# A change to a kernel

A Trainium2 kernel in Tile for eight cores. Each change is traced through the code before it is run; then its result is given, and at the end why.

## The inputs

From the reference program:

~~~python
kernel_name = 'mk_prb_d1_jaxref_r4_b561d4'
_drawn_inputs = setup_float32
def setup_float32(seed: int=0):
    np.random.seed(seed)
    _w = jnp.asarray
    def _L0_attn_setup():
        import jax, jax.numpy as jnp
        import numpy as np
        D_MODEL = 512
        NUM_HEADS = 16
        DK = D_MODEL // NUM_HEADS
        key = jax.random.key(0)
        kx, kq, kk, kv, ko = jax.random.split(key, 5)
        s = 1.0 / np.sqrt(D_MODEL)
        return {'x': jax.random.normal(kx, (4, 512, D_MODEL), dtype=jnp.float32), 'Wq': jax.random.normal(kq, (D_MODEL, D_MODEL), dtype=jnp.float32) * s, 'Wk': jax.random.normal(kk, (D_MODEL, D_MODEL), dtype=jnp.float32) * s, 'Wv': jax.random.normal(kv, (D_MODEL, D_MODEL), dtype=jnp.float32) * s, 'Wo': jax.random.normal(ko, (D_MODEL, D_MODEL), dtype=jnp.float32) * s}
    _L0_attn_in = _L0_attn_setup()
    def _L0_ffn_setup():
        import jax, jax.numpy as jnp
        import numpy as np
        B, S, H, I = (1, 64, 512, 1536)
        def _quantized_matmul(x, w, scale):
            wq = w.astype(jnp.float8_e4m3fn).astype(x.dtype)
            y = jnp.einsum('bsi,io->bso', x, wq)
            return y * scale
        key = jax.random.key(0)
        ks = jax.random.split(key, 7)
        return {'x': jax.random.normal(ks[0], (B, S, H), dtype=jnp.float32), 'gate_w': jax.random.normal(ks[1], (H, I), dtype=jnp.float32) * 0.02, 'up_w': jax.random.normal(ks[2], (H, I), dtype=jnp.float32) * 0.02, 'down_w': jax.random.normal(ks[3], (I, H), dtype=jnp.float32) * 0.02, 'gate_scale': jax.random.uniform(ks[4], (I,), dtype=jnp.float32, minval=0.5, maxval=1.5), 'up_scale': jax.random.uniform(ks[5], (I,), dtype=jnp.float32, minval=0.5, maxval=1.5), 'down_scale': jax.random.uniform(ks[6], (H,), dtype=jnp.float32, minval=0.5, maxval=1.5)}
    _L0_ffn_in = _L0_ffn_setup()
    _d = {'L0_attn_x': _L0_attn_in['x'], 'L0_attn_Wq': _L0_attn_in['Wq'], 'L0_attn_Wk': _L0_attn_in['Wk'], 'L0_attn_Wv': _L0_attn_in['Wv'], 'L0_attn_Wo': _L0_attn_in['Wo'], 'L0_ffn_gate_w': _L0_ffn_in['gate_w'], 'L0_ffn_up_w': _L0_ffn_in['up_w'], 'L0_ffn_down_w': _L0_ffn_in['down_w'], 'L0_ffn_gate_scale': _L0_ffn_in['gate_scale'], 'L0_ffn_up_scale': _L0_ffn_in['up_scale'], 'L0_ffn_down_scale': _L0_ffn_in['down_scale']}
    _x0 = _d['L0_attn_x']
    _d['L0_attn_x'] = jax.random.normal(jax.random.fold_in(jax.random.key(0), 1), (4, 1024, 512), dtype=_x0.dtype)
    del _x0
    return _d
def setup_float32(seed=0):
    import zlib
    import numpy as np
    out = dict(_drawn_inputs(seed))
    spreads = {}
    factors = {}
    for name, (base, spread) in spreads.items():
        noise = np.random.default_rng([zlib.crc32(name.encode()), seed]).standard_normal(out[name].shape)
        drawn = base * np.exp(spread * noise) if base else spread * noise
        out[name] = jnp.asarray(drawn.astype(out[name].dtype))
    for name, factor in factors.items():
        out[name] = (out[name] * factor).astype(out[name].dtype)
    return out
def setup_inputs():
    return {k: jnp.asarray(v).astype(jnp.bfloat16) for k, v in setup_float32(0).items()}
~~~

## The kernel

This version passes the check below.

~~~python
import contextlib
from concourse import mybir
import concourse.bass as bass
from concourse.masks import make_identity
from concourse.libnrt import PhysicalAddress, get_dma_mask_from_physical, logical_to_physical_core_id
BF = mybir.dt.bfloat16
F32 = mybir.dt.float32
I16 = mybir.dt.int16
I32 = mybir.dt.int32
AX = mybir.AxisListType
ALU = mybir.AluOpType
ACT = mybir.ActivationFunctionType
GROUPS = [list(range(8))]
def input_shard_spec():
    return {
        "L0_attn_x": (("core_a", "core_b"), None, None),
        "L0_attn_Wq": ("hbm", None),
        "L0_attn_Wk": ("hbm", None),
        "L0_attn_Wv": ("hbm", None),
        "L0_ffn_gate_w": (("core_a", "core_b"), "hbm"),
        "L0_ffn_up_w": (("core_a", "core_b"), "hbm"),
        "L0_ffn_down_w": (("core_a", "core_b"), "hbm"),
        "L0_ffn_gate_scale": ("hbm",),
        "L0_ffn_up_scale": ("hbm",),
        "L0_ffn_down_scale": ("hbm",),
    }
FULL = {0: [[(0, 0, 0, 512)], [(1, 128, 0, 384), (3, 384, 384, 128)]],
        1: [[(k, 0, 0, 512)] for k in range(5)] + [[(5, 128, 0, 384), (7, 384, 384, 128)]]}
def rounds_of(c):
    own = [[(g, *e) for e in rnd] for g in range(2) for rnd in FULL[c]]
    both = [[(g, 4 * c + 2, 256, 256 * g, 256) for g in range(2)]]
    at = len(own) if c == 0 else len(FULL[c])
    return own[:at] + both + own[at:]
def phys_of(arm, r):
    return logical_to_physical_core_id(arm.logical - arm.logical % 8 + r, arm.node_id_4, trn_type="TRN2")
def route(arm, src, dst):
    return get_dma_mask_from_physical(phys_of(arm, src), phys_of(arm, dst))
def ones_in(mask):
    return bin(mask).count("1")
def kernel(tc, ins, outs):
    with tc.manual_schedule(engines=None):
        kernel_body(tc, ins, outs)
def kernel_body(tc, ins, outs):
    nc = tc.nc
    x = ins["L0_attn_x"]
    out = outs[0]
    with contextlib.ExitStack() as st:
        sb = st.enter_context(tc.tile_pool(name="sb", bufs=1))
        work = st.enter_context(tc.tile_pool(name="work", bufs=3))
        ppool = st.enter_context(tc.tile_pool(name="pp", bufs=10))
        ps = st.enter_context(tc.tile_pool(name="ps", bufs=4, space=bass.MemoryType.PSUM))
        pss = st.enter_context(tc.tile_pool(name="pss", bufs=1, space=bass.MemoryType.PSUM))
        qpool = st.enter_context(tc.tile_pool(name="qpool", bufs=1))
        early_st = contextlib.ExitStack()
        early = early_st.enter_context(tc.tile_pool(name="early", bufs=1))
        x_sb = sb.tile([128, 8, 512], BF, name="x_sb")
        wnat = {n: early.tile([128, 2, 512], BF, name=n + "n") for n in ("Wq", "Wk", "Wv")}
        def loadx(eng, t, n):
            eng.dma_start(out=x_sb[:, t:t + n, :],
                          in_=x[0, 128 * t:128 * (t + n), :].rearrange("(t p) d -> p t d", p=128))
        def loadw(eng, n):
            eng.dma_start(out=wnat[n][:], in_=ins["L0_attn_" + n][:, :].rearrange("(t p) d -> p t d", p=128))
        loadx(nc.sync, 0, 1)
        loadx(nc.scalar, 1, 1)
        loadx(nc.sync, 2, 1)
        loadx(nc.scalar, 3, 1)
        loadw(nc.sync, "Wq")
        loadw(nc.scalar, "Wk")
        loadw(nc.sync, "Wv")
        gl = early.tile([128, 768], BF, name="gl")
        ul = early.tile([128, 768], BF, name="ul")
        dl = qpool.tile([128, 3, 256], BF, name="dl")
        gsb = early.tile([128, 768], BF, name="gsb")
        usb = early.tile([128, 768], BF, name="usb")
        dsb = qpool.tile([128, 256], BF, name="dsb")
        won = early.tile([128, 4, 2, 256], BF, name="won")
        wo_v = ins["L0_attn_Wo"][:, :].rearrange("(t p) d -> p t d", p=128)
        loadx(nc.sync, 4, 2)
        loadx(nc.scalar, 6, 2)
        nc.sync.dma_start(out=gl[:], in_=ins["L0_ffn_gate_w"][:, :])
        nc.sync.dma_start(out=gsb[:], in_=ins["L0_ffn_gate_scale"][:].partition_broadcast(128))
        nc.sync.dma_start(out=ul[:], in_=ins["L0_ffn_up_w"][:, :])
        nc.sync.dma_start(out=usb[:], in_=ins["L0_ffn_up_scale"][:].partition_broadcast(128))
        nc.sync.dma_start(out=dl[:], in_=ins["L0_ffn_down_w"][:, :].rearrange("(a p) d -> p a d", p=128))
        nc.sync.dma_start(out=dsb[:], in_=ins["L0_ffn_down_scale"][:].partition_broadcast(128))
        ident = sb.tile([128, 128], BF, name="ident")
        make_identity(nc, ident[:])
        mhalf = sb.tile([128, 1], F32, name="mhalf")
        nc.gpsimd.memset(mhalf[:], -0.5)
        warm = sb.tile([128, 1], F32, name="warm")
        nc.scalar.activation(out=warm[:], in_=mhalf[:], func=ACT.Exp)
        V = sb.tile([128, 8, 8, 33], BF, name="V")
        nc.gpsimd.memset(V[:, :, :, 32:33], 1.0)
        pid = nc.partition_id()
        h = pid % 2
        nc.sync.dma_start(out=won[:, :, 0, :], in_=wo_v[:, :, bass.ds(h * 256, 256)])
        nc.sync.dma_start(out=won[:, :, 1, :], in_=wo_v[:, :, bass.ds((1 - h) * 256, 256)])
        gq = sb.tile([128, 768], BF, name="gq")
        uq = sb.tile([128, 768], BF, name="uq")
        dq = sb.tile([128, 3, 256], BF, name="dq")
        gw = sb.tile([128, 8, 768], BF, name="gw")
        uw = sb.tile([128, 8, 768], BF, name="uw")
        dw = sb.tile([128, 8, 768], BF, name="dw")
        snd = [sb.tile([128, 256], BF, name=f"snd{j}") for j in range(4)]
        rcv = [sb.tile([128, 256], BF, name=f"rcv{j}") for j in range(4)]
        osb = [sb.tile([128, 512], BF, name=f"osb{j}") for j in range(4)]
        og = [sb.tile([128, 7, 512], BF, name=f"og{j}") for j in range(4)]
        shared = [t[:] for t in (gw, uw, dw, *rcv, *og)]
        cc = st.enter_context(tc.collective(replica_groups=GROUPS, shared_outs=shared, sems=16))
        def bcast(dst, src, k):
            cc.remote_dma_broadcast_einops(dst, src, remote_sem=cc.sems[k], repeat="R p f -> S p R f")
            cc.wait_inc(cc.sems[k], 16, acquire=[dst])
        def send(arm, dst_ap, src_ap, k, dst):
            me = arm.logical % 8
            pa = PhysicalAddress.from_phys(phys_of(arm, dst))
            cc.remote_dma(dst_ap, src_ap, remote_sem=cc.sems[k], pid=pa.pnc, routing_id=pa.rid,
                          dma_engine_mask=route(arm, me, dst))
        def evac(dst, src, eng):
            if eng == "v":
                nc.vector.tensor_copy(dst, src)
            else:
                nc.scalar.copy(dst, src)
        wT = {n: sb.tile([128, 4, 256], BF, name=n + "T") for n in wnat}
        WoT = sb.tile([128, 4, 512], BF, name="WoT")
        def transpose4(dst, src, eng):
            p = ps.tile([128, 4, 128], BF, name="tp", tag="ps")
            for k in range(4):
                nc.tensor.transpose(p[:, k, :], src[:, 128 * k:128 * k + 128], ident[:])
            evac(dst, p[:], eng)
        def transpose_w(n, o, eng):
            transpose4(wT[n][:, :, 128 * o:128 * o + 128], wnat[n][:, o, :], eng)
        def transpose_wo(o, eng):
            transpose4(WoT[:, :, 128 * o:128 * o + 128], won[:, o].rearrange("p s c -> p (s c)"), eng)
        xnT = sb.tile([128, 4, 1024], BF, name="xnT")
        xown = sb.tile([128, 4, 4, 128], BF, name="xown")
        mvs, rss, xns = {}, {}, {}
        s6s, ves = {}, {}
        def ln_stats(t):
            s6s[t] = work.tile([128, 6], F32, name="s6")
            nc.vector.bn_stats(s6s[t][:], x_sb[:, t, :])
        def ln_aggr(t):
            mvs[t] = work.tile([128, 2], F32, name="mv", bufs=4)
            nc.vector.bn_aggr(mvs[t][:], s6s[t][:])
        def ln_rstd(t):
            ve = work.tile([128, 1], F32, name="ve")
            nc.vector.tensor_scalar(ve[:], mvs[t][:, 1:2], 1e-5, None, op0=ALU.add)
            rss[t] = work.tile([128, 1], F32, name="rs", bufs=4)
            nc.gpsimd.tensor_tensor(rss[t][:], ve[:], mhalf[:], op=ALU.pow)
        def ln_norm(t):
            xns[t] = early.tile([128, 512], BF, name="xn", bufs=6)
            nc.vector.tensor_scalar(xns[t][:], x_sb[:, t, :], mvs[t][:, 0:1], rss[t][:], op0=ALU.subtract, op1=ALU.mult)
        def ln_t(t, eng):
            transpose4(xnT[:, :, 128 * t:128 * t + 128], xns[t][:], eng)
        QTT = sb.tile([128, 2048], BF, name="QTT")
        KTT = sb.tile([128, 2048], BF, name="KTT")
        QT = [QTT[:, 0:1024], QTT[:, 1024:2048]]
        KT = [KTT[:, 0:1024], KTT[:, 1024:2048]]
        def qk(n, dst, g, lo, w, eng):
            p = ps.tile([128, 512], F32, name="mm", tag="ps")
            for k in range(4):
                nc.tensor.matmul(p[:, 0:w], lhsT=wT[n][:, k, 128 * g:128 * g + 128], rhs=xnT[:, k, lo:lo + w],
                                 start=(k == 0), stop=(k == 3))
            evac(dst[g][:, lo:lo + w], p[:, 0:w], eng)
        def vproj(t, eng):
            p = ps.tile([128, 256], F32, name="mmv", tag="ps")
            for k in range(4):
                nc.tensor.matmul(p[:], lhsT=xnT[:, k, 128 * t:128 * t + 128], rhs=wT["Wv"][:, k, :],
                                 start=(k == 0), stop=(k == 3))
            evac(V[:, t, :, 0:32], p[:].rearrange("p (h d) -> p h d", h=8), eng)
        MAGIC = float(1.5 * 2.0 ** 20)
        qtmp = {}
        def quant_a(src, nm):
            e = qpool.tile([128, 768], I16, name="qe")
            nc.vector.tensor_scalar(e[:], src.bitcast(I16), 0x7F80, None, op0=ALU.bitwise_and)
            qtmp[nm] = e2 = qpool.tile([128, 768], BF, name="qe2", bufs=2)
            nc.vector.tensor_scalar(e2[:], e[:].bitcast(BF), 2.0 ** -6, MAGIC, op0=ALU.max, op1=ALU.mult)
        def quant_b(src, nm, eng):
            t = qpool.tile([128, 768], F32, name="qt")
            eng.tensor_tensor(t[:], src, qtmp[nm][:], op=ALU.add)
            qtmp[nm, "r"] = r = qpool.tile([128, 768], BF, name="qr")
            eng.tensor_tensor(r[:], t[:], qtmp[nm][:], op=ALU.subtract)
        def quant_c(dst, scale, nm):
            r = qtmp[nm, "r"]
            rv = r[:].rearrange("p (a c) -> p a c", a=3) if nm == "d" else r[:]
            nc.vector.tensor_tensor(dst, rv, scale, op=ALU.mult)
        Pt = {}
        def score_round(c, rnd):
            s = pss.tile([128, 4, 512], F32, name="sc")
            for (g, kt, qo, po, w) in rnd:
                for hh in range(4):
                    r = slice(32 * hh, 32 * hh + 32)
                    nc.tensor.matmul(s[:, hh, po:po + w], lhsT=KT[g][r, 128 * kt:128 * kt + 128],
                                     rhs=QT[g][r, 512 * c + qo:512 * c + qo + w], start=True, stop=True)
            pt = ppool.tile([128, 4, 512], BF, name="pt")
            nc.scalar.activation(out=pt[:], in_=s[:], func=ACT.Exp, scale=float(32 ** -0.5))
            for (g, kt, qo, po, w) in rnd:
                if kt >= 4 * c:
                    nc.gpsimd.affine_select(out=pt[:, :, po:po + 128], in_=pt[:, :, po:po + 128],
                                            pattern=[[0, 4], [1, 128]], compare_op=ALU.is_ge, fill=0.0,
                                            base=0, channel_multiplier=-1)
                Pt[g, c, kt] = (pt, po - qo)
        RC = sb.tile([128, 2, 8, 4, 1], F32, name="RC")
        an = sb.tile([128, 8, 2, 4, 32], BF, name="an")
        anf = an[:].rearrange("p t g h d -> p (t g h) d")
        def av(g, t0):
            c = t0 // 4
            p = ps.tile([128, 2, 4, 33], F32, name="av", tag="ps")
            for b in range(2):
                t = t0 + b
                for hh in range(4):
                    for kt in range(t + 1):
                        pt, d = Pt[g, c, kt]
                        q0 = 128 * (t - 4 * c) + d
                        nc.tensor.matmul(p[:, b, hh, :], lhsT=pt[:, hh, q0:q0 + 128], rhs=V[:, kt, 4 * g + hh, :],
                                         start=(kt == 0), stop=(kt == t))
            rc = RC[:, g, t0:t0 + 2]
            nc.vector.reciprocal(rc, p[:, :, :, 32:33])
            nc.vector.tensor_tensor(an[:, t0:t0 + 2, g], p[:, :, :, 0:32], rc.to_broadcast([128, 2, 4, 32]), op=ALU.mult)
        onec = sb.tile([128, 1], BF, name="onec")
        nc.gpsimd.memset(onec[:], 1.0)
        N_SUMS = 128 * 64
        def check_sums():
            rc = RC[:].rearrange("p g t h o -> p (g t h o)")
            lo = work.tile([128, 64], F32, name="lo")
            nc.vector.tensor_scalar(lo[:], rc, 1e-30, None, op0=ALU.is_ge)
            ok = work.tile([128, 64], BF, name="ok")
            nc.vector.scalar_tensor_tensor(ok[:], rc, 1e20, lo[:], op0=ALU.is_le, op1=ALU.mult)
            return ok
        def count_sums(ok):
            p = ps.tile([1, 64], F32, name="cnt", tag="ps")
            nc.tensor.matmul(p[:], lhsT=onec[:], rhs=ok[:], start=True, stop=True)
            cnt = work.tile([1, 1], I32, name="cnti")
            with nc.allow_low_precision("a count below 2**14"):
                nc.vector.tensor_reduce(cnt[:], p[:], axis=AX.X, op=ALU.add)
            return cnt
        def attention_true_max():
            sc = float(32 ** -0.5)
            ki = ppool.tile([128, 1024], I32, name="ki", tag="pt")
            nc.gpsimd.iota(ki[:], pattern=[[1, 1024]], base=0, channel_multiplier=-1)
            kp = ppool.tile([128, 1024], F32, name="kp", tag="pt")
            nc.vector.tensor_copy(kp[:], ki[:])
            with tc.For_i(0, 2, 1, hint_engines=()) as g:
                first = work.tile([128, 1], F32, name="first")
                nc.vector.memset(first[:], 0.0)
                with tc.For_i(0, 8, 1, hint_engines=()) as t:
                    pen = ppool.tile([128, 1024], F32, name="pen", tag="pt")
                    nc.vector.tensor_scalar(pen[:], kp[:], first[:], -3.0e38, op0=ALU.is_gt, op1=ALU.mult)
                    nc.vector.tensor_scalar(first[:], first[:], 128.0, None, op0=ALU.add)
                    for hh in range(4):
                        r = slice(32 * hh, 32 * hh + 32)
                        s = pss.tile([128, 4, 512], F32, name="sc")
                        sp = s[:, 0:2, :].rearrange("p a b -> p (a b)")
                        qkh = ppool.tile([32, 1152], BF, name="qkh", tag="pt")
                        nc.vector.tensor_copy(qkh[:, 0:128], QTT[r, bass.ds(g * 1024 + t * 128, 128)])
                        nc.vector.tensor_copy(qkh[:, 128:1152], KTT[r, bass.ds(g * 1024, 1024)])
                        for c in range(2):
                            nc.tensor.matmul(s[:, c, :], lhsT=qkh[:, 0:128], rhs=qkh[:, 128 + 512 * c:640 + 512 * c],
                                             start=True, stop=True)
                        sf = ppool.tile([128, 1024], F32, name="sf", tag="pt")
                        nc.vector.tensor_tensor(sf[:], sp, pen[:], op=ALU.add)
                        nb = work.tile([128, 1], F32, name="nb")
                        nc.vector.tensor_reduce(nb[:], sf[:], axis=AX.X, op=ALU.max)
                        nc.vector.tensor_scalar(nb[:], nb[:], -sc, None, op0=ALU.mult)
                        pr = ppool.tile([128, 1024], BF, name="pr", tag="pt")
                        nc.scalar.activation(out=pr[:], in_=sf[:], func=ACT.Exp, scale=sc, bias=nb[:])
                        tp = s[:, 2, :].bitcast(BF).rearrange("p (a b) -> p a b", a=8)
                        for kt in range(8):
                            nc.tensor.transpose(tp[:, kt, :], pr[:, 128 * kt:128 * kt + 128], ident[:])
                        prT = ppool.tile([128, 8, 128], BF, name="prT", tag="pt")
                        nc.vector.tensor_copy(prT[:], tp)
                        pa = s[:, 3, 0:33]
                        for kt in range(8):
                            nc.tensor.matmul(pa.unsqueeze(1), lhsT=prT[:, kt, :], rhs=V[:, kt, bass.ds(g * 4 + hh, 1), :],
                                             start=(kt == 0), stop=(kt == 7))
                        rc = work.tile([128, 1], F32, name="rc1")
                        nc.vector.reciprocal(rc[:], pa[:, 32:33])
                        nc.vector.tensor_scalar(anf[:, bass.ds(t * 8 + g * 4 + hh, 1), :], pa[:, 0:32].unsqueeze(1), rc[:], None,
                                                op0=ALU.mult)
        keep = {}
        def exchange(j):
            p = ps.tile([128, 2, 2, 128], BF, name="tpa", tag="ps")
            for b in range(2):
                for g in range(2):
                    nc.tensor.transpose(p[:, b, g, :], an[:, 2 * j + b, g].rearrange("p h d -> p (h d)"), ident[:])
            pv = p[:].rearrange("p b g q -> p b (g q)")
            keep[j] = late.tile([128, 256], BF, name=f"keep{j}")
            nc.vector.tensor_copy(snd[j][:].unsqueeze(1), pv[:, bass.ds(1 - h, 1), :])
            nc.vector.tensor_copy(keep[j][:].unsqueeze(1), pv[:, bass.ds(h, 1), :])
        def exchange_send(js):
            for arm in tc.SwitchCoreId([mybir.EngineType.Pool], n=256):
                me = arm.logical % 8
                for j in js:
                    send(arm, rcv[j][:], snd[j][:], 3 + j, me ^ 1)
                for j in js:
                    cc.wait_inc(cc.sems[3 + j], ones_in(route(arm, me ^ 1, me)), acquire=[rcv[j][:]])
        gwv = gw[:].rearrange("p (k s) c -> p k s c", k=4)
        uwv = uw[:].rearrange("p (k s) c -> p k s c", k=4)
        dwv = dw[:].rearrange("p (r s) (a c) -> p r a s c", r=4, a=3)
        xo = xown[:].rearrange("p k j t -> p k (j t)")
        hT = []
        pgs = {}
        def take_own(k):
            nc.vector.tensor_copy(xown[:, k].unsqueeze(2),
                                  xnT[:, k, :].rearrange("p (j s t) -> p j s t", j=4, s=2)[:, :, bass.ds(h, 1), :])
        def ffn_gate(m):
            hf, cc0 = m // 6, (m % 6) * 128
            pgs[m] = pg = ps.tile([128, 512], F32, name="mmg", tag="ps")
            for k in range(4):
                nc.tensor.matmul(pg[:], lhsT=gwv[:, k, hf, cc0:cc0 + 128], rhs=xo[:, k, :], start=(k == 0), stop=(k == 3))
            th = work.tile([128, 512], F32, name="th", bufs=2)
            nc.scalar.activation(out=th[:], in_=pg[:], func=ACT.Tanh, scale=0.5)
            sg = pgs[m] = work.tile([128, 512], F32, name="sg", bufs=2)
            nc.vector.scalar_tensor_tensor(sg[:], th[:], 1.0, pg[:], op0=ALU.add, op1=ALU.mult)
        held = []
        def ffn_up(m, hold=False):
            hf, cc0 = m // 6, (m % 6) * 128
            pu = ps.tile([128, 512], F32, name="mmu", tag="ps")
            for k in range(4):
                nc.tensor.matmul(pu[:], lhsT=uwv[:, k, hf, cc0:cc0 + 128], rhs=xo[:, k, :], start=(k == 0), stop=(k == 3))
            def rest():
                nc.vector.scalar_tensor_tensor(hT[m][:], pgs[m][:], 0.5, pu[:], op0=ALU.mult, op1=ALU.mult)
            held.append(rest) if hold else rest()
        def final(j, lo, w):
            p = ps.tile([128, 512], F32, name="mmo", tag="ps")
            pv = p[:, 0:w] if w < 512 else p[:].rearrange("p (s c) -> p s c", s=2)
            for m in range(12):
                rhs = dwv[:, m // 3, m % 3, lo // 256, lo % 256:lo % 256 + w] if w < 512 else dwv[:, m // 3, m % 3, :, :]
                nc.tensor.matmul(pv, lhsT=hT[m][:, 128 * j:128 * j + 128], rhs=rhs, start=(m == 0), stop=False)
            for k in range(4):
                src = keep[j] if k < 2 else rcv[j]
                nc.tensor.matmul(p[:, 0:w], lhsT=src[:, 128 * (k % 2):128 * (k % 2) + 128], rhs=WoT[:, k, lo:lo + w],
                                 start=False, stop=(k == 3))
            nc.vector.tensor_tensor(osb[j][:, lo:lo + w].unsqueeze(1), p[:, 0:w].unsqueeze(1),
                                    x_sb[:, bass.ds(2 * j + h, 1), lo:lo + w], op=ALU.add)
        def out_send(j, lo, w, k):
            ov = out[:, 256 * j:256 * j + 256, lo:lo + w].rearrange("b (s p) d -> p b s d", p=128)
            hi = lo + w
            for arm in tc.SwitchCoreId([mybir.EngineType.Pool, mybir.EngineType.SP, mybir.EngineType.Activation], n=256):
                me = arm.logical % 8
                if me:
                    send(arm, og[j][:, me - 1, lo:hi], osb[j][:, lo:hi], k, 0)
                else:
                    cc.wait_entry_barrier(synchronizes=[])
                    cc.wait_inc(cc.sems[k], sum(ones_in(route(arm, r, 0)) for r in range(1, 8)), acquire=[og[j][:, :, lo:hi]])
                    nc.sync.dma_start(out=out[0, 256 * j:256 * j + 128, lo:hi], in_=osb[j][:, lo:hi])
                    nc.sync.dma_start(out=ov[:, 1:4, 0, :], in_=og[j][:, 1:7:2, lo:hi])
                    nc.scalar.dma_start(out=ov[:, :, 1, :], in_=og[j][:, 0:7:2, lo:hi])
        warm_ps = pss.tile([128, 4, 512], F32, name="sc")
        wv_ = warm_ps[:].rearrange("p a b -> p (a b)").bitcast(BF)
        def spin(n):
            for i in range(n):
                nc.tensor.transpose(wv_[:, 128 * (i % 8):128 * (i % 8) + 128], ident[:], ident[:])
        spin(32)
        ln_stats(0)
        ln_stats(1)
        ln_aggr(0)
        ln_stats(2)
        ln_rstd(0)
        ln_aggr(1)
        ln_rstd(1)
        ln_stats(3)
        ln_norm(0)
        ln_aggr(2)
        ln_norm(1)
        ln_rstd(2)
        ln_aggr(3)
        ln_rstd(3)
        ln_norm(2)
        ln_norm(3)
        ln_stats(4)
        ln_stats(5)
        ln_aggr(4)
        ln_stats(6)
        ln_rstd(4)
        ln_aggr(5)
        ln_rstd(5)
        transpose_w("Wq", 0, "s")
        spin(8)
        transpose_w("Wk", 0, "s")
        spin(4)
        ln_t(0, "s")
        spin(4)
        ln_t(1, "s")
        spin(10)
        ln_t(2, "s")
        qk("Wq", QT, 0, 0, 256, "s")
        ln_t(3, "s")
        qk("Wk", KT, 0, 0, 256, "s")
        spin(4)
        qk("Wq", QT, 0, 256, 256, "s")
        qk("Wk", KT, 0, 256, 256, "s")
        ln_norm(4)
        ln_aggr(6)
        ln_stats(7)
        ln_rstd(6)
        ln_norm(5)
        ln_aggr(7)
        ln_rstd(7)
        ln_norm(6)
        quant_a(gl[:], "g")
        ln_norm(7)
        NPS, NP = 4, 10
        SEM = 0.12
        clk = {"pe": 10.3, "s": 10.5, "v": 13.7, "p": 12.9}
        slots = [0.0] * NPS
        slot_i = [0]
        psl = [0.0] * NP
        done = {("q", 0, 0): 10.5, ("k", 0, 0): 10.5, ("n", 4): 11.0, ("n", 5): 12.0, ("n", 6): 12.8, ("n", 7): 13.8, "ga": 13.5}
        INF = 1e9
        def dep(needs):
            return max([0.0] + [done.get(n, INF) for n in needs])
        class U:
            def __init__(self, name, fn, pe, ev, needs=(), after=0.0):
                self.name, self.fn, self.pe, self.ev, self.needs, self.after = name, fn, pe, ev, needs, after
            def start(self):
                return max(clk["pe"], dep(self.needs), slots[slot_i[0] % NPS], self.after)
            def emit(self):
                s0 = self.start()
                end = clk["pe"] = s0 + self.pe
                eng = min(self.ev, key=lambda e: max(clk[e], end + SEM) + self.ev[e])
                self.fn(eng)
                fin = clk[eng] = max(clk[eng], end + SEM) + self.ev[eng]
                slots[slot_i[0] % NPS] = fin + SEM
                slot_i[0] += 1
                done[self.name] = fin + SEM
        class Gate(U):
            def emit(self):
                s0 = self.start()
                end = clk["pe"] = s0 + self.pe
                self.fn("s")
                clk["s"] = max(clk["s"], end + SEM) + 0.48
                fin = clk["v"] = max(clk["v"], clk["s"] + SEM) + 0.6
                slots[slot_i[0] % NPS] = fin + SEM
                slot_i[0] += 1
                done[self.name] = end
                done[self.name + ("sg",)] = fin
        class Round:
            def __init__(self, c, rnd, i):
                self.c, self.rnd, self.i = c, rnd, i
                self.gs = {e[0] for e in rnd}
            def start(self):
                need = [(n, g, self.c) for n in "qk" for g in self.gs]
                return max(clk["pe"], dep(need), done.get("sc", 0.0), psl[self.i % NP])
            def emit(self):
                end = clk["pe"] = self.start() + 0.47
                score_round(self.c, self.rnd)
                fin = clk["s"] = max(clk["s"], end + SEM) + 1.76
                done["sc"] = fin + SEM
                psl[self.i % NP] = INF
                users[self.i % NP] = {(g, self.c) for g in self.gs}
                for (g, kt, qo, po, w) in self.rnd:
                    if kt >= 4 * self.c:
                        fin = clk["p"] = max(clk["p"], fin + SEM) + 0.58
                    done["p", g, self.c, kt] = fin + SEM
        users = {}
        class AV(U):
            def emit(self):
                U.emit(self)
                _, g, t0 = self.name
                if t0 % 4 == 2:
                    for i, left in users.items():
                        if (g, t0 // 4) in left:
                            left.discard((g, t0 // 4))
                            if not left:
                                psl[i] = clk["pe"] + SEM
        class B:
            def __init__(self, name, fn, eng, cost, needs=(), delay=0.0):
                self.name, self.fn, self.eng, self.cost, self.needs, self.delay = name, fn, eng, cost, needs, delay
            def start(self):
                return max(clk[self.eng], dep(self.needs))
            def emit(self):
                fin = clk[self.eng] = self.start() + self.cost
                self.fn()
                done[self.name] = fin + SEM + self.delay
        V512, V512F = {"v": 0.33, "s": 0.48}, {"v": 0.6, "s": 0.48}
        rounds = [Round(c, rnd, i) for i, (c, rnd) in enumerate((c, rnd) for c in range(2) for rnd in rounds_of(c))]
        qu = lambda n, dst, g, c: U((n[1], g, c), lambda e: qk(n, dst, g, 512 * c, 512, e), 1.05, V512F,
                                    [("x", t) for t in range(4 * c, 4 * c + 4)] + (["wq1", "wk1"] if g else []))
        for t in range(4):
            done["x", t] = 9.0
        lnt = lambda t: U(("x", t), lambda e: ln_t(t, e), 0.27, V512, [("n", t)])
        vp = lambda t: U(("v", t), lambda e: vproj(t, e), 0.54, {"v": 0.33, "s": 0.32}, ["wv0", "wv1", ("x", t)])
        avu = lambda g, t0: AV(("av", g, t0), lambda e: av(g, t0), 0.1 * (2 * t0 + 3) + 0.1, {"v": 0.65},
                               [("p", g, t0 // 4, kt) for kt in range(t0 + 2)] + [("v", kt) for kt in range(t0 + 2)])
        units = [U(f"w{n}1", lambda e, n=n: transpose_w("W" + n, 1, e), 0.27, V512) for n in "qk"]
        units += [qu("Wq", QT, 1, 0), qu("Wk", KT, 1, 0)]
        units += [lnt(t) for t in range(4, 8)]
        units += [U(f"wv{o}", lambda e, o=o: transpose_w("Wv", o, e), 0.27, V512, after=9.0) for o in range(2)]
        units += [qu("Wq", QT, 0, 1), qu("Wk", KT, 0, 1)]
        units += [vp(t) for t in range(4)]
        units += [qu("Wq", QT, 1, 1), qu("Wk", KT, 1, 1)]
        units += [avu(g, t0) for g in range(2) for t0 in (0, 2)]
        units += [vp(t) for t in range(4, 8)]
        units += [U(("wo", o), lambda e, o=o: transpose_wo(o, e), 0.27, V512, after=16.0) for o in range(4)]
        units += [avu(g, t0) for g in range(2) for t0 in (4, 6)]
        for m in range(12):
            units.append(Gate(("fg", m), lambda e, m=m: ffn_gate(m), 1.05, None, ["gw", "late", "xo"]))
            units.append(U(("fu", m), lambda e, m=m: ffn_up(m, hold[0]), 1.05, {"v": 0.6}, ["uw", ("fg", m), ("fg", m)]))
        dlf = dl[:].rearrange("p a c -> p (a c)")
        dqf = dq[:].rearrange("p a c -> p (a c)")
        dscale = dsb[:].unsqueeze(1).to_broadcast([128, 3, 256])
        bg = [B("gb", lambda: quant_b(gl[:], "g", nc.gpsimd), "p", 3.4, ["ga"]),
              B("ua", lambda: quant_a(ul[:], "u"), "v", 0.7),
              B("gc", lambda: (quant_c(gq[:], gsb[:], "g"), bcast(gw[:], gq[:], 0)), "v", 0.47, ["gb"]),
              B("ub", lambda: quant_b(ul[:], "u", nc.gpsimd), "p", 3.4, ["ua", "gc"]),
              B("uc", lambda: (quant_c(uq[:], usb[:], "u"), bcast(uw[:], uq[:], 1)), "v", 0.47, ["ub"]),
               B("xo", lambda: [take_own(k) for k in range(4)], "v", 0.8, [("x", t) for t in range(4, 8)]),
               B("da", lambda: quant_a(dlf, "d"), "v", 0.7, ["xo", "uc", ("fu", 3)]),
               B("db", lambda: quant_b(dlf, "d", nc.vector), "v", 1.9, ["da"]),
               B("dc", lambda: (quant_c(dq[:], dscale, "d"), bcast(dw[:], dqf, 2)), "v", 0.47, ["db"])]
        def open_late():
            nonlocal late
            early_st.close()
            late = st.enter_context(tc.tile_pool(name="late", bufs=1, reuse_waits="tile"))
            hT.extend(late.tile([128, 512], BF, name=f"hT{m}") for m in range(12))
        late = None
        bg.append(B("late", open_late, "p", 0.0, ["xo", "uc", "wv0", "wv1"] + [("wo", o) for o in range(4)]))
        bgs = [[b for b in bg if b.eng == "v"], [b for b in bg if b.eng == "p"]]
        def attention_left():
            return rounds or any(u.name[0] == "av" for u in units)
        hold = [False]
        def tail_steps():
            ok = check_sums()
            yield
            yield
            cnt = count_sums(ok)
            slot_i[0] += 1
            yield
            hold[0] = True
            yield
            hold[0] = False
            n_ok = nc.values_load(cnt[:], min_val=0, max_val=N_SUMS)
            with tc.If(n_ok < N_SUMS):
                attention_true_max()
            for j in range(4):
                exchange(j)
            exchange_send([0, 1, 2, 3])
            for fn in held:
                fn()
            yield
        steps = tail_steps()
        while rounds or units or any(bgs):
            if not attention_left():
                next(steps, None)
            if "gc" in done and "gw" not in done:
                done["gw"] = done["gc"] + 6.0
            if "uc" in done and "uw" not in done:
                done["uw"] = max(done["uc"] + 6.0, done["gw"] + 4.5)
            pick = None
            if rounds and rounds[0].start() <= clk["pe"] + 0.3:
                pick = rounds[0]
            else:
                cands = [u for u in units if u.start() < INF] + rounds[:1]
                cands = [u for u in cands if u.start() < INF]
                soon = [u for u in cands if u.start() <= clk["pe"] + 0.05]
                pick = soon[0] if soon else min(cands, key=lambda u: u.start(), default=None)
            t_pick = pick.start() if pick else INF
            ready = [b for b in bgs if b and b[0].start() < INF and b[0].start() <= t_pick + 0.8]
            if ready:
                ready[0].pop(0).emit()
                continue
            assert pick is not None
            (units if pick in units else rounds).remove(pick)
            pick.emit()
        for _ in steps:
            pass
        for k, (j, lo, w) in enumerate([(0, 0, 256), (0, 256, 256), (1, 0, 256), (1, 256, 256), (2, 0, 256), (2, 256, 256), (3, 0, 256),
                                        (3, 256, 128), (3, 384, 128)], 7):
            final(j, lo, w)
            out_send(j, lo, w, k)
~~~

## The check

Each version is built for the chip and then run in the instruction-level simulator with its race detector on. The run must end, and the outputs must be finite and agree with the reference within bounds. A version can fail by a data race, a semaphore race, a deadlock, NaN or inf, wrong values, a read of memory that it has not written, or a refusal by the build. The simulator fills memory that was never written with NaN and refuses most reads of bytes that still belong to an earlier tile. Tile gives a tile its slot at its first write; tiles of one tag take their slots in the order in which the code first writes them, while other ready work may be reordered; a deadlock over slots is found when the kernel is built.

## Change 1, to the kernel above

~~~diff
--- before.py
+++ after.py
@@ -75,8 +75,8 @@
         dsb = qpool.tile([128, 256], BF, name="dsb")
         won = early.tile([128, 4, 2, 256], BF, name="won")
         wo_v = ins["L0_attn_Wo"][:, :].rearrange("(t p) d -> p t d", p=128)
-        loadx(nc.sync, 4, 2)
-        loadx(nc.scalar, 6, 2)
+        loadx(nc.scalar, 4, 2)
+        loadx(nc.sync, 6, 2)
         nc.sync.dma_start(out=gl[:], in_=ins["L0_ffn_gate_w"][:, :])
         nc.sync.dma_start(out=gsb[:], in_=ins["L0_ffn_gate_scale"][:].partition_broadcast(128))
         nc.sync.dma_start(out=ul[:], in_=ins["L0_ffn_up_w"][:, :])
@@ -106,7 +106,7 @@
         osb = [sb.tile([128, 512], BF, name=f"osb{j}") for j in range(4)]
         og = [sb.tile([128, 7, 512], BF, name=f"og{j}") for j in range(4)]
         shared = [t[:] for t in (gw, uw, dw, *rcv, *og)]
-        cc = st.enter_context(tc.collective(replica_groups=GROUPS, shared_outs=shared, sems=16))
+        cc = st.enter_context(tc.collective(replica_groups=GROUPS, shared_outs=shared, sems=15))
         def bcast(dst, src, k):
             cc.remote_dma_broadcast_einops(dst, src, remote_sem=cc.sems[k], repeat="R p f -> S p R f")
             cc.wait_inc(cc.sems[k], 16, acquire=[dst])
@@ -367,13 +367,6 @@
         ln_rstd(3)
         ln_norm(2)
         ln_norm(3)
-        ln_stats(4)
-        ln_stats(5)
-        ln_aggr(4)
-        ln_stats(6)
-        ln_rstd(4)
-        ln_aggr(5)
-        ln_rstd(5)
         transpose_w("Wq", 0, "s")
         spin(8)
         transpose_w("Wk", 0, "s")
@@ -381,31 +374,22 @@
         ln_t(0, "s")
         spin(4)
         ln_t(1, "s")
-        spin(10)
+        spin(4)
         ln_t(2, "s")
         qk("Wq", QT, 0, 0, 256, "s")
-        ln_t(3, "s")
+        ln_t(3, "v")
         qk("Wk", KT, 0, 0, 256, "s")
-        spin(4)
+        transpose_w("Wv", 0, "v")
+        transpose_w("Wv", 1, "v")
         qk("Wq", QT, 0, 256, 256, "s")
         qk("Wk", KT, 0, 256, 256, "s")
-        ln_norm(4)
-        ln_aggr(6)
-        ln_stats(7)
-        ln_rstd(6)
-        ln_norm(5)
-        ln_aggr(7)
-        ln_rstd(7)
-        ln_norm(6)
-        quant_a(gl[:], "g")
-        ln_norm(7)
         NPS, NP = 4, 10
         SEM = 0.12
-        clk = {"pe": 10.3, "s": 10.5, "v": 13.7, "p": 12.9}
+        clk = {"pe": 10.0, "s": 10.1, "v": 9.2, "p": 7.4}
         slots = [0.0] * NPS
         slot_i = [0]
         psl = [0.0] * NP
-        done = {("q", 0, 0): 10.5, ("k", 0, 0): 10.5, ("n", 4): 11.0, ("n", 5): 12.0, ("n", 6): 12.8, ("n", 7): 13.8, "ga": 13.5}
+        done = {("q", 0, 0): 10.2, ("k", 0, 0): 10.2, "wv0": 8.9, "wv1": 9.3}
         INF = 1e9
         def dep(needs):
             return max([0.0] + [done.get(n, INF) for n in needs])
@@ -484,22 +468,29 @@
                                [("p", g, t0 // 4, kt) for kt in range(t0 + 2)] + [("v", kt) for kt in range(t0 + 2)])
         units = [U(f"w{n}1", lambda e, n=n: transpose_w("W" + n, 1, e), 0.27, V512) for n in "qk"]
         units += [qu("Wq", QT, 1, 0), qu("Wk", KT, 1, 0)]
+        units += [vp(t) for t in range(4)]
         units += [lnt(t) for t in range(4, 8)]
-        units += [U(f"wv{o}", lambda e, o=o: transpose_w("Wv", o, e), 0.27, V512, after=9.0) for o in range(2)]
         units += [qu("Wq", QT, 0, 1), qu("Wk", KT, 0, 1)]
-        units += [vp(t) for t in range(4)]
         units += [qu("Wq", QT, 1, 1), qu("Wk", KT, 1, 1)]
         units += [avu(g, t0) for g in range(2) for t0 in (0, 2)]
         units += [vp(t) for t in range(4, 8)]
         units += [U(("wo", o), lambda e, o=o: transpose_wo(o, e), 0.27, V512, after=16.0) for o in range(4)]
         units += [avu(g, t0) for g in range(2) for t0 in (4, 6)]
         for m in range(12):
-            units.append(Gate(("fg", m), lambda e, m=m: ffn_gate(m), 1.05, None, ["gw", "late", "xo"]))
+            units.append(Gate(("fg", m), lambda e, m=m: ffn_gate(m), 1.05, None, ["gw", "late", "xo"] + [("fu", m - 2)] * (m > 1)))
             units.append(U(("fu", m), lambda e, m=m: ffn_up(m, hold[0]), 1.05, {"v": 0.6}, ["uw", ("fg", m), ("fg", m)]))
         dlf = dl[:].rearrange("p a c -> p (a c)")
         dqf = dq[:].rearrange("p a c -> p (a c)")
         dscale = dsb[:].unsqueeze(1).to_broadcast([128, 3, 256])
-        bg = [B("gb", lambda: quant_b(gl[:], "g", nc.gpsimd), "p", 3.4, ["ga"]),
+        def stats(t):
+            ln_stats(t)
+            ln_aggr(t)
+            ln_rstd(t)
+        st_ = lambda t: B(("st", t), lambda: stats(t), "v", 0.8, delay=0.75)
+        nm_ = lambda t: B(("n", t), lambda: ln_norm(t), "v", 0.33, [("st", t)])
+        bg = [st_(4), st_(5), nm_(4), st_(6), nm_(5), st_(7), nm_(6), nm_(7),
+              B("ga", lambda: quant_a(gl[:], "g"), "v", 0.7),
+              B("gb", lambda: quant_b(gl[:], "g", nc.gpsimd), "p", 3.4, ["ga"]),
               B("ua", lambda: quant_a(ul[:], "u"), "v", 0.7),
               B("gc", lambda: (quant_c(gq[:], gsb[:], "g"), bcast(gw[:], gq[:], 0)), "v", 0.47, ["gb"]),
               B("ub", lambda: quant_b(ul[:], "u", nc.gpsimd), "p", 3.4, ["ua", "gc"]),
@@ -565,6 +556,6 @@
         for _ in steps:
             pass
         for k, (j, lo, w) in enumerate([(0, 0, 256), (0, 256, 256), (1, 0, 256), (1, 256, 256), (2, 0, 256), (2, 256, 256), (3, 0, 256),
-                                        (3, 256, 128), (3, 384, 128)], 7):
+                                        (3, 256, 256)], 7):
             final(j, lo, w)
             out_send(j, lo, w, k)
~~~

### Trace

1. The hunks, in order.
 - `loadx` of tiles 4-5 moves to the scalar queue and 6-7 to sync. Both write `x_sb`.
 - `sems=16` becomes `sems=15`.
 - `ln_stats`, `ln_aggr` and `ln_rstd` of tiles 4-6 leave the prologue. Tags are `s6`, `mv`, `ve`, `rs`.
 - `spin(10)` becomes `spin(4)`, and a later `spin(4)` goes. `ln_t(3)` evacuates on the Vector engine. `transpose_w("Wv", 0/1, "v")` enters. Norms 4-7, stats 7 and `quant_a(gl)` leave.
 - `clk` and `done` get new constants. `wv0`, `wv1` become preset; `("n",4..7)` and `ga` are no longer preset.
 - `vp(0..3)` moves ahead of `lnt`, the Wv units go, and `Gate` m>1 needs `("fu", m - 2)`. New `bg` entries `st`, `n` and `ga` appear.
 - The last two output chunks merge into `(3, 256, 256)`.

2. Loads. `loadx(nc.scalar, 4, 2)` writes `x_sb[:, 4:6, :]` and `loadx(nc.sync, 6, 2)` writes `x_sb[:, 6:8, :]`, both [128, 2, 512]. The regions are disjoint and their union is unchanged. Readers are `bn_stats`, `ln_norm` and the residual add in `final`, and Tile tracks each as a dependency on the tile. The Trainium skill's DMA page says issuing queues share the same 16 engines and that only a completion semaphore orders data; Tile supplies that wait for either queue.

3. Semaphores. Are 15 enough? `bcast` uses 0, 1, 2. `exchange_send` uses 3+j, so 3..6. The last loop has eight entries enumerated from 7, so 7..14. The highest index is 14, so 15 suffices, and each semaphore still serves one exchange.

4. The merged chunk. For j=3, lo=256, w=256: `p[:, 0:256]`, and `rhs = dwv[:, m // 3, m % 3, 1, 0:256]`, 256 columns. The Wo part uses `WoT[:, k, 256:512]`. `osb[3][:, 256:512]` is written once, sent into `og[3][:, me - 1, 256:512]`, and stored to `lo:hi`. Chunks j=0..2 already have this form. Output columns 0..511 of j=3 are covered by (3,0,256) and this entry, with no overlap and no hole.

5. Slots of the layer-norm tags. `mv` and `rs` have 4 buffers. Tiles 0..3 are all normalised before the loop starts. `st_(4)` takes the first pair, released by the already emitted `ln_norm(0)`. The Vector list order is st4, st5, n4, st6, n5, st7, n6, n7. At st7 the live `mv` are 6 and 7 only, with 4 and 5 normalised. `s6` and `ve` have 3 and each dies inside `stats(t)`. `xn` has 6: norms 4 and 5 take unused slots; norms 6 and 7 take those of 0 and 1, released by `ln_t(0)` and `ln_t(1)`. Every release is emitted earlier.

6. Does any `ln_norm(t)` come before its statistics? `nm_` needs `("st", t)`, and list heads pop in order. `lnt(t)` needs `("n", t)`, which is no longer preset, so a transpose cannot be emitted before `xns[t]` exists. First trip: `rounds[0].start()` is max(10.0, 10.2) = 10.2, within 0.3 of `clk["pe"]`; st4 starts at 9.2 and is emitted first, then st5 at 10.0, then n4 at max(10.8, 10.87) = 10.87, still under 11.0. st6 would start at 11.2, so the round goes. Progress holds.

7. Can the generator stall at `assert pick is not None`? `vp` and `late` need `wv0`, `wv1`, which are preset, and the two `transpose_w("Wv", ...)` calls really precede the loop. `ga` is produced by `B("ga", ...)` on "v" with no needs; `gb` on "p" needs it. The chain gb, ua, gc, ub, uc, xo, da has no back edge except `da` needing `("fu", 3)`. `fu` needs `fg` and `uw`; `fg` needs gw, late, xo and `fu` two earlier, with no cycle: fg0, fg1, fu0, fg2, and so on to fu11. The queue order ga, ua is also legal for `qe` (1 buffer, consumed inside `quant_a`) and for `qe2` (2 buffers: g, u; the third, d, follows gb).

8. Prologue PSUM. `ps` has four slots. `ln_t(3, "v")`, the qk of Wk, and the two Wv transposes each evacuate immediately in emission order, so a fifth tile waits only on earlier evacuations. `tensor_copy` may read PSUM in bf16, which the skill's PSUM page allows at element alignment. `wT["Wv"]` has both 128-column halves written by o=0 and o=1 before any `vproj` reads its 256 columns. `V`'s ones column is set by the earlier memset. The spins write only `warm_ps`, whose last use now comes earlier, ahead of the first `sc`; no reader depended on the removed ones.

9. The gate dependency. `sg` has two buffers and `ffn_gate(m)` takes the slot of m-2, released by `rest()` of `ffn_up(m-2)`. Could a gate precede that? The added need forbids it, except when `rest` is held: `done` is set although `rest` is not emitted. `hold[0]` is True for one loop pass only; on the next, `next(steps)` runs `for fn in held: fn()` before any pick. At most one `rest` is held and no gate slips in between.

10. A held up-projection keeps one `ps` slot while `exchange(0..3)` asks for four. With slots drawn from those free, exchange 3 takes the slot that exchange 0's Vector copies release, both emitted earlier. Under a strict ring it would meet the held slot, whose release comes after it. Tile's allocator is described as a free pool, which favours the first; which unit is picked in that pass cannot be read off cheaply. This remains the weak point.

11. Score tiles. `pt` has ten slots for 5 + 13 = 18 rounds. Round 10 waits in the model until round 0's users have been emitted by `AV`; round 15 needs `av(0, 6)`, whose inputs end at round 11. `av(g, t0)` needs a subset of the needs of `av(g, t0 + 2)` and is listed first, so the releases counted are real. The new clocks alter timing, not these conditions.

12. Pool `late` over `early`. `open_late` needs xo (hence transposes 4-7), uc, Wv and all `wo`. wq1 and wk1 head the unit list with no needs and go long before `wo`, which has `after=16.0`. Norms, gl and ul are consumed by then, and `reuse_waits="tile"` orders the reuse. `keep` needs `late` open at the exchange; attention runs 18 rounds of 1.76, well past uc.

13. Weighing. Semaphore count, output chunk, slot releases and generator needs all close. The riskiest new access is `ln_norm(t)` inside the loop, closed by `nm_ = lambda t: B(("n", t), ..., [("st", t)])`. The residual risk is a deadlock through the held PSUM tile. A pass is forecast.

Verdict before the run: it passes the check (chance of passing: 86 in 100).

### Result

The version passed the check.

## Why change 1 passed

A near version deadlocked:

~~~text
concourse.bass_interp.DeadlockException: Deadlock detected!
Tile sg_791 (needed by I-792, InstTensorScalarPtr from kernel.py::313) is waiting for a slot of tag 'sg' (without tag= or offset=, a tile's tag is its name) of pool 'work' (bufs=2); all of that tag's slots are held by sg_766, sg_782.
Tile mmg_832 (needed by I-833, InstMatmult from kernel.py::309) is waiting for a slot of tag 'ps' of pool 'ps' (bufs=4); all of that tag's slots are held by mmg_784, mmu_801, mmu_807, mmu_826.
If the tiles on a line above must be live at the same time, raise bufs= for their tag or give some of them another tag.
[cut]
~~~

From that version to this one:

~~~diff
--- before.py
+++ after.py
@@ -478,5 +478,5 @@
         units += [avu(g, t0) for g in range(2) for t0 in (4, 6)]
         for m in range(12):
-            units.append(Gate(("fg", m), lambda e, m=m: ffn_gate(m), 1.05, None, ["gw", "late", "xo"]))
+            units.append(Gate(("fg", m), lambda e, m=m: ffn_gate(m), 1.05, None, ["gw", "late", "xo"] + [("fu", m - 2)] * (m > 1)))
             units.append(U(("fu", m), lambda e, m=m: ffn_up(m, hold[0]), 1.05, {"v": 0.6}, ["uw", ("fg", m), ("fg", m)]))
         dlf = dl[:].rearrange("p a c -> p (a c)")
~~~

The place most exposed is the `sg` tag, `bufs=2`. `ffn_gate(m)` writes a new `sg` on the Vector engine, and only `rest()` of `ffn_up(m)` reads it and frees its slot. The scheduling loop lets gates go once `gw`, `late` and `xo` are done, while ups also need `uw`, modelled at least 4.5 after `gw` and 6.0 after `uc`. Nothing in the near version's needs stopped a third gate from being emitted before the first up. The added `[("fu", m - 2)] * (m > 1)` does: gate 2 needs `("fu", 0)`.

The message agrees. `sg_791` waits while `sg_766` and `sg_782` hold both slots. Their readers are likely the `rest()` multiplies of `mmu_801` and `mmu_807`, written after I-792 on the same in-order Vector queue, so the wait cannot end. `mmg_832` is the knock-on: `mmg_784`, whose own `sg` is likely the stuck one, and three `mmu` tiles fill the four `ps` slots.

The rule comes from the code and the message: under `tc.manual_schedule`, where each engine issues its instructions in the order written, a slot's release must not stand behind its waiter on one queue. In-order VectorE is also what the Trainium skill's PSUM page states. The build found this, so no program reached a chip. The held `rest` opens no gap: `fn()` runs before the next pick.

The trace in hindsight. The forecast was right. Step 9 decided it: it named the two `sg` buffers, the release in `rest()` and the added need. 18 rounds, round 15 freed by `av(0, 6)`, eight chunks on semaphores 7 to 14, and n4 starting at 10.87 all hold. Step 13 ranked `ln_norm(t)` as riskiest, although the near version broke at the `sg` slot that step 9 had closed. Step 10 left the held `mmu` tile against four `tpa` tiles open and leaned on the allocator being a free pool; the pass shows no deadlock there, but not whether a held up actually occurred. Step 12's "well past uc" is an estimate from the code's own clocks.

To carry over. When a change re-times a generator that emits producers and consumers separately, check that each producer's needs keep it no further ahead of the consumer than the `bufs` of the tile between them, above all when both run on one in-order engine.
